# LoRA-adapted feed-forward layer followed by top-two expert feed-forward with residual

A Trainium2 kernel in raw Bass, and a series of changes to it. Each change is traced through the code, then its result is given.

The kernel runs four chunks of 512 tokens through a LoRA-adapted feed-forward layer (steps 0 to 31), then through two router-chosen experts (steps 32 to 95), and adds the residual. Each fp32 operand of the feed-forward matmuls is split into a high and a low `F32R` part, and `three` accumulates three matmuls per block into PSUM. LoRA products go through `out_ps` and `spare_ps`; the vector engine adds them to the base weights in `w_sum`, the scalar engine rounds the sum into `w_hi`, and the vector engine writes the remainder to `w_lo`. On the tensor queue `up(s)` fills one of three `hid_ps` banks and `down(s - LAG)` accumulates into `out_ps`. Each engine has its own instruction stream, and counting semaphores such as `s_prod`, `s_wsum`, `s_whi`, `s_wlo`, `s_split` and `s_down` order them.

## The inputs

The reference program's inputs, by name, type and shape:

~~~text
x: float32 [2, 1024, 256]
itok_B_0_7: int32 [2]
L0_cond_wi: float32 [1024, 256]
L0_cond_wo: float32 [256, 1024]
L0_cond_common_wi_a: float32 [16, 256]
L0_cond_common_wi_b: float32 [1024, 16]
L0_cond_common_wo_a: float32 [16, 1024]
L0_cond_common_wo_b: float32 [256, 16]
L0_cond_experts_wi_a: float32 [8, 16, 256]
L0_cond_experts_wi_b: float32 [8, 1024, 16]
L0_cond_experts_wo_a: float32 [8, 16, 1024]
L0_cond_experts_wo_b: float32 [8, 256, 16]
L0_ffn_gate_w: float32 [256, 8]
L0_ffn_w1: float32 [8, 256, 1024]
L0_ffn_b1: float32 [8, 1024]
L0_ffn_w2: float32 [8, 1024, 256]
L0_ffn_b2: float32 [8, 256]
~~~

## The kernel

This version passes the check below.

~~~python
from contextlib import ExitStack
import concourse.bass as bass
from concourse import mybir
F32 = mybir.dt.float32
F32R = mybir.dt.float32r
BF16 = mybir.dt.bfloat16
I32 = mybir.dt.int32
ALU = mybir.AluOpType
ACT = mybir.ActivationFunctionType
AX_X = mybir.AxisListType.X
P = 128
TOK = 512
LAG = 2
NH = LAG + 1
ALPHA = 2.0
TOP_K = 2
def build(nc, ids, xT, wiT, woT, lora, gate, w1, w2, b12, outT):
    D, NTOK = xT.shape
    F = wiT.shape[1]
    E = w1.shape[0]
    NB = ids.shape[1]
    KD = D // P
    FB = F // P
    CH = NTOK // NB // TOK
    NCH = NB * CH
    WCOL = 2 * KD * F
    DOWN = KD * F
    QCOL = WCOL // 4
    NQ = 4
    LR = lora.shape[1]
    G = LR // 3
    LCOL = lora.shape[2]
    assert QCOL == F and KD == 2 and FB == 8 and NB == 2 and CH == 2 and D == 2 * P
    N_COND = NCH * FB
    N_STEP = N_COND + NCH * TOP_K * FB
    def step_info(s):
        if s < N_COND:
            g, f = divmod(s, FB)
            return g, g, g // CH, 0, f, f == 0, f == FB - 1
        g, i = divmod(s - N_COND, TOP_K * FB)
        k, f = divmod(i, FB)
        return NCH + g, g, g // CH, k, f, i == 0, i == TOP_K * FB - 1
    def last_step(g):
        return FB * (g + 1) - 1 if g < NCH else N_COND + TOP_K * FB * (g - NCH + 1) - 1
    EXPERT_REGION = {(0, 0): 2, (0, 1): 0, (1, 0): 1, (1, 1): 2}
    REGION_FREE = {(0, 0): 0, (0, 1): last_step(CH - 1) + 1, (1, 0): N_COND,
                   (1, 1): last_step(NCH + CH - 1) - FB + 1}
    def region(s):
        _, _, b, k, _, _, _ = step_info(s)
        return b if s < N_COND else EXPERT_REGION[b, k]
    def up_piece(b, kd, f0, width):
        return b, kd * F + f0, width
    def down_piece(b, i):
        return b, DOWN + i * TOK, TOK
    Q, H = F // 4, F // 2
    PIECES = [up_piece(0, 0, 0, Q), up_piece(0, 1, 0, Q), up_piece(0, 0, Q, Q), up_piece(0, 1, Q, Q),
              down_piece(0, 0), up_piece(0, 0, H, H), up_piece(0, 1, H, H),
              down_piece(0, 1), down_piece(0, 2), down_piece(0, 3)]
    ROW0 = len(PIECES)
    PIECES += [up_piece(1, 0, 0, H), up_piece(1, 1, 0, H), up_piece(1, 0, H, H), up_piece(1, 1, H, H)]
    PIECES += [down_piece(1, i) for i in range(4)]
    SPARE = 2 * KD
    PIECE_BANK = [0, 1, 2, 3, SPARE, 2, 3, SPARE, 2, 3] + [SPARE] * (len(PIECES) - ROW0)
    def pieces_until(b, col, width):
        return max(n for n, (pb, at, w) in enumerate(PIECES) if pb == b and at < col + width and col < at + w) + 1
    def piece_before(n):
        return max((m for m in range(n) if PIECE_BANK[m] == PIECE_BANK[n]), default=None)
    UP_A, UP_B, DOWN_B, DOWN_A = 0, D, D + F, 2 * D + F
    LOTS = [[("A", UP_A, D), ("B", UP_B, Q)], [("B", UP_B + Q, H - Q)],
            [("B", DOWN_B, D), ("A", DOWN_A, Q)], [("B", UP_B + H, F - H)], [("A", DOWN_A + Q, F - Q)]]
    VECTOR_LOTS = (0, 1)
    def lot_cols(i):
        return slice(LOTS[i][0][1], LOTS[i][-1][1] + LOTS[i][-1][2])
    def lots_of(n):
        _, at, w = PIECES[n]
        if at < DOWN:
            a, b = (UP_A, D), (UP_B + at % F, w)
        else:
            a, b = (DOWN_A + (at - DOWN) // D * P, w // D * P), (DOWN_B, D)
        return [i for i, lot in enumerate(LOTS)
                if any(x < at + w and at < x + y for _, at, w in lot for x, y in (a, b))]
    X_AT = {2: 1, 12: 2, 18: 3}
    LORA_AT = {3: 0, 4: 1, 5: 2, 6: 3, 7: 4}
    PIECES_AT = {1: [5, 6], 2: [7], 3: [8], 4: [9]}
    PIECES_AT.update({s: [n] for s, n in zip((7, 8, 9, 10, 11, 13, 14, 15), range(ROW0, len(PIECES)))})
    EARLY_PRODUCTS = 4
    PRODUCTS_AT = {**PIECES_AT, 0: [4, 5, 6], 1: []}
    ROUTE_AT = {last_step(CH - 1) + 4: 0, last_step(NCH - 1) + 4: 1}
    QUARTER_AT = dict(zip((23, 25, 27, 29, 31, 33, 35, 37,
                           40, 42, 44, 46, 58, 60, 62, 64), range(NB * TOP_K * NQ)))
    DRAIN_AT = {last_step(g) + LAG: g for g in range(2 * NCH - 1)}
    NSUM = 3
    WARM_UP = 14
    with ExitStack() as ctx:
        def sb(name, shape, dt=F32):
            return ctx.enter_context(nc.sbuf_tensor(name, shape, dt))
        def sem(name):
            return ctx.enter_context(nc.semaphore(name))
        hid_ps = ctx.enter_context(nc.psum_tensor("hid_ps", [P, NH, TOK], F32))
        out_ps = ctx.enter_context(nc.psum_tensor("out_ps", [P, 2 * KD, TOK], F32))
        spare_ps = ctx.enter_context(nc.psum_tensor("spare_ps", [P, TOK], F32))
        x_sb = sb("x_sb", [P, KD, NTOK])
        act_hi = sb("act_hi", [P, NCH, KD, TOK], F32R)
        act_lo = sb("act_lo", [P, NCH, KD, TOK], F32R)
        w_hi = sb("w_hi", [P, 3, WCOL], F32R)
        w_lo = sb("w_lo", [P, 3, WCOL], F32R)
        stage = sb("stage", [P, NQ, QCOL])
        stage_cols = stage[:, :, :].rearrange("p q c -> p (q c)")
        w_sum = sb("w_sum", [P, NSUM, TOK])
        lora_raw = sb("lora_raw", [LR, LCOL])
        lora_st = sb("lora_st", [LR, LCOL], F32R)
        hid = sb("hid", [P, 2, TOK])
        zeros = hid[:, 0, 0:TOK // 2].bitcast(BF16)
        hid_hi = sb("hid_hi", [P, NH, TOK], F32R)
        hid_lo = sb("hid_lo", [P, NH, TOK], F32R)
        gate_sb = sb("gate_sb", [P, KD, E])
        bias_sb = sb("bias_sb", [P, NB, TOP_K, FB + KD])
        tok_sum = sb("tok_sum", [P, NCH, KD])
        rank = sb("rank", [P, E])
        logit = sb("logit", [P, E])
        neg_max = sb("neg_max", [P, 1])
        expo = sb("expo", [P, E])
        exp_sum = sb("exp_sum", [P, 1])
        prob = sb("prob", [P, E])
        key = sb("key", [P, E])
        onehot = sb("onehot", [P, E])
        small = sb("small", [P, 8])
        mix = sb("mix", [P, NB, TOP_K])
        mixed_b2 = sb("mixed_b2", [P, NB, 2, KD])
        chosen = sb("chosen", [P, NB, TOP_K], I32)
        s_gate, s_out = sem("s_gate"), sem("s_out")
        s_x0 = [sem(f"s_x0{kd}") for kd in range(KD)]
        s_x = [None] + [sem(f"s_x{c}") for c in range(1, NCH)]
        s_wi = {f0: sem(f"s_wi{f0}") for f0 in (0, Q, H)}
        s_wo = [sem(f"s_wo{h}") for h in range(2)]
        s_lora = [[sem(f"s_lora{b}{i}") for i in range(len(LOTS))] for b in range(NB)]
        s_stage = [sem(f"s_stage{q}") for q in range(NQ)]
        s_bias = [[sem(f"s_bias{b}{k}") for k in range(TOP_K)] for b in range(NB)]
        s_up = sem("s_up")
        s_down = sem("s_down")
        s_last = sem("s_last")
        s_prod = sem("s_prod")
        s_logit = sem("s_logit")
        s_hid = sem("s_hid")
        s_x0hi = sem("s_x0hi")
        s_xhi = sem("s_xhi")
        s_lhi = sem("s_lhi")
        s_whi = sem("s_whi")
        s_qhi = sem("s_qhi")
        s_chi = sem("s_chi")
        s_exp = sem("s_exp")
        s_hhi = sem("s_hhi")
        s_split = sem("s_split")
        s_wsum = sem("s_wsum")
        s_wlo = sem("s_wlo")
        s_qlo = sem("s_qlo")
        s_clo = sem("s_clo")
        s_route = sem("s_route")
        s_nmax = sem("s_nmax")
        s_pick = sem("s_pick")
        s_mix = sem("s_mix")
        s_b2 = sem("s_b2")
        s_fin = sem("s_fin")
        s_lastfin = sem("s_lastfin")
        s_x0lo = sem("s_x0lo")
        s_xlo = sem("s_xlo")
        s_llo = [[sem(f"s_llo{b}{i}") for i in range(len(LOTS))] for b in range(NB)]
        s_zero = sem("s_zero")
        s_rank = sem("s_rank")
        def f32(ap):
            return ap.bitcast(F32)
        def chunk(c):
            return slice(c * TOK, (c + 1) * TOK)
        def piece_cols(n):
            return slice(PIECES[n][1], PIECES[n][1] + PIECES[n][2])
        def piece_bank(n):
            bank = spare_ps[:, :] if PIECE_BANK[n] == SPARE else out_ps[:, PIECE_BANK[n], :]
            return bank[:, 0:PIECES[n][2]]
        def lora_lo(eng, b, i):
            for side, at, width in LOTS[i]:
                rows = slice(G, 2 * G) if side == "A" else slice(2 * G, 3 * G)
                part = lora_st[rows, at:at + width]
                yield eng, s_llo[b][i], part, lora_raw[rows, at:at + width]
        def load_x0(eng, kd):
            eng.dma_start(x_sb[:, kd, chunk(0)], xT[kd * P:(kd + 1) * P, chunk(0)]).then_inc(s_x0[kd], 16)
        def last_half(n):
            return n // 2, slice(n % 2 * TOK // 2, (n % 2 + 1) * TOK // 2)
        def store_half(eng, n):
            kd, half = last_half(n)
            cols = slice((NCH - 1) * TOK + half.start, (NCH - 1) * TOK + half.stop)
            eng.wait_ge(s_lastfin, n + 1)
            eng.dma_start(outT[kd * P:(kd + 1) * P, cols], x_sb[:, kd, cols]).then_inc(s_out, 16)
        block = ctx.enter_context(nc.Block())
        @block.sync
        def _(eng):
            def number(ap):
                return eng.value_load(ap, min_val=0, max_val=E - 1)
            def load_up(f0, f1):
                eng.dma_start(stage[:, 0:KD, f0:f1], wiT[:, f0:f1].rearrange("(k p) f -> p k f", p=P))\
                   .then_inc(s_wi[f0], 16)
            def load_down(h):
                eng.dma_start(stage[:, 2 + h, :].rearrange("p (f d) -> p f d", d=D),
                              woT[h * F // 2:(h + 1) * F // 2, :].rearrange("(f p) d -> p f d", p=P))\
                   .then_inc(s_wo[h], 16)
            def load_lora(b, i, e):
                cols = lot_cols(i)
                eng.dma_start(lora_raw[:, cols], lora[bass.ds(e, 1), :, cols].rearrange("e r c -> (e r) c"))\
                   .then_inc(s_lora[b][i], 16)
            load_up(0, Q)
            e = number(ids[0:1, 0:1])
            load_lora(0, 0, e)
            load_x0(eng, 1)
            load_lora(0, 1, e)
            load_up(Q, H)
            load_lora(0, 2, e)
            load_down(0)
            load_lora(0, 3, e)
            load_up(H, F)
            load_lora(0, 4, e)
            load_down(1)
            for c in range(1, NCH):
                eng.dma_start(x_sb[:, :, chunk(c)], xT[:, chunk(c)].rearrange("(k p) t -> p k t", p=P))\
                   .then_inc(s_x[c], 16)
            eng.dma_start(gate_sb[:, :, :], gate.rearrange("(k p) e -> p k e", p=P)).then_inc(s_gate, 16)
            e = number(ids[0:1, 1:2])
            for i in range(len(LOTS)):
                eng.wait_ge(s_llo[0][i], len(LOTS[i]))
                load_lora(1, i, e)
            quarter = 0
            for b in range(NB):
                for k in range(TOP_K):
                    eng.wait_ge(s_pick, TOP_K * b + k + 1)
                    e_bk = number(chosen[0:1, b, k:k + 1])
                    eng.dma_start(bias_sb[:, b, k, :], b12[bass.ds(e_bk, 1), :, :].rearrange("e p c -> (e p) c"))\
                       .then_inc(s_bias[b][k], 16)
                    for q in range(NQ):
                        if quarter < NQ:
                            eng.wait_ge(s_wsum, len(PIECES))
                        else:
                            eng.wait_ge(s_qlo, quarter - NQ + 1)
                        if q < 2:
                            src = w1[bass.ds(e_bk, 1), q * P:(q + 1) * P, :].rearrange("e p f -> (e p) f")
                            dst = stage[:, q, :]
                        else:
                            rows = slice((q - 2) * F // 2, (q - 1) * F // 2)
                            src = w2[bass.ds(e_bk, 1), rows, :].rearrange("e (f p) d -> p (e f) d", p=P)
                            dst = stage[:, q, :].rearrange("p (f d) -> p f d", d=D)
                        eng.dma_start(dst, src).then_inc(s_stage[q], 16)
                        quarter += 1
            for c in range(NCH - 1):
                for kd in range(KD):
                    eng.wait_ge(s_fin, KD * c + kd + 1)
                    eng.dma_start(outT[kd * P:(kd + 1) * P, chunk(c)], x_sb[:, kd, chunk(c)]).then_inc(s_out, 16)
            for n in range(0, 2 * KD, 2):
                store_half(eng, n)
            eng.wait_ge(s_out, 16 * ((NCH - 1) * KD + 2 * KD))
        @block.gpsimd
        def _(eng):
            last = []
            def after_last(s, count):
                if last:
                    eng.wait_ge(*last[0])
                last[:] = [(s, count)]
            for e in range(E):
                after_last(s_rank, e + 1)
                eng.memset(rank[:, e:e + 1], float(E - e)).then_inc(s_rank, 1)
            def x_lo(c):
                after_last(s_xlo, c)
                eng.wait_ge(s_xhi, c)
                eng.tensor_tensor(act_lo[:, c, :, :], x_sb[:, :, chunk(c)], f32(act_hi[:, c, :, :]),
                                  ALU.subtract).then_inc(s_xlo, 1)
            def factors_lo(b, i):
                eng.wait_ge(s_lhi, len(LOTS) * b + i + 1)
                for n, (_, s, part, raw) in enumerate(lora_lo(eng, b, i)):
                    after_last(s, n + 1)
                    eng.tensor_tensor(part, raw, f32(part), ALU.subtract).then_inc(s, 1)
            for i in range(len(LOTS)):
                if i not in VECTOR_LOTS:
                    factors_lo(0, i)
            for s in range(N_COND):
                if s in LORA_AT:
                    factors_lo(1, LORA_AT[s])
                if s in X_AT:
                    x_lo(X_AT[s])
        @block.scalar
        def _(eng):
            def x0_hi(kd):
                eng.wait_ge(s_x0[kd], 16)
                eng.activation(act_hi[:, 0, kd, :], x_sb[:, kd, chunk(0)], ACT.Copy).then_inc(s_x0hi, 1)
            def x_hi(c):
                eng.wait_ge(s_x[c], 16)
                eng.activation(act_hi[:, c, :, :], x_sb[:, :, chunk(c)], ACT.Copy).then_inc(s_xhi, 1)
            def lora_hi(b, i):
                eng.wait_ge(s_lora[b][i], 16)
                if b:
                    eng.wait_ge(s_prod, max(n for n in range(ROW0) if i in lots_of(n)) + 1)
                eng.activation(lora_st[:, lot_cols(i)], lora_raw[:, lot_cols(i)], ACT.Copy).then_inc(s_lhi, 1)
            def piece_hi(n):
                eng.wait_ge(s_wsum, n + 1)
                b, _, width = PIECES[n]
                eng.activation(w_hi[:, b, piece_cols(n)], w_sum[:, n % NSUM, 0:width], ACT.Copy).then_inc(s_whi, 1)
            def hidden(s):
                g, c, b, k, f, _, _ = step_info(s)
                eng.wait_ge(s_up, s + 1)
                if s < N_COND:
                    if s >= NH:
                        eng.wait_ge(s_down, s - NH + 1)
                    eng.activation(hid_hi[:, s % NH, :], hid_ps[:, s % NH, :], ACT.Relu).then_inc(s_hid, 1)
                else:
                    eng.wait_ge(s_split, s - 1)
                    if f == 0:
                        eng.wait_ge(s_bias[b][k], 16)
                    eng.activation(hid[:, s % 2, :], hid_ps[:, s % NH, :], ACT.Gelu,
                                   bias=bias_sb[:, b, k, f:f + 1]).then_inc(s_hid, 1)
            def cond_out(g):
                eng.wait_ge(s_down, last_step(g) + 1)
                for kd in range(KD):
                    eng.activation(act_hi[:, g, kd, :], out_ps[:, KD * (g % 2) + kd, :], ACT.Copy,
                                   accum_out=tok_sum[:, g, kd:kd + 1]).then_inc(s_chi, 1)
            def router_exp(b):
                eng.wait_ge(s_nmax, b + 1)
                eng.activation(expo[:, :], logit[:, :], ACT.Exp, bias=neg_max[:, 0:1],
                               accum_out=exp_sum[:, 0:1]).then_inc(s_exp, 1)
            def quarter_hi(n):
                e, q = divmod(n, NQ)
                b, k = divmod(e, TOP_K)
                eng.wait_ge(s_stage[q], 16 * (e + 1))
                if q == 0:
                    eng.wait_ge(s_down, REGION_FREE[b, k])
                scale = 1.0
                if q >= 2:
                    eng.wait_ge(s_mix, TOP_K * b + k + 1)
                    scale = mix[:, b, k:k + 1]
                eng.activation(w_hi[:, EXPERT_REGION[b, k], q * QCOL:(q + 1) * QCOL], stage[:, q, :], ACT.Copy,
                               scale=scale).then_inc(s_qhi, 1)
            load_x0(eng, 0)
            x0_hi(0)
            lora_hi(0, 0)
            x0_hi(1)
            lora_hi(0, 1)
            lora_hi(0, 2)
            for n in range(3):
                piece_hi(n)
            lora_hi(0, 3)
            piece_hi(3)
            for s in range(N_STEP):
                hidden(s)
                if s == 0:
                    piece_hi(4)
                    lora_hi(0, 4)
                for n in PIECES_AT.get(s, ()):
                    piece_hi(n)
                if s in X_AT:
                    x_hi(X_AT[s])
                if s in LORA_AT:
                    lora_hi(1, LORA_AT[s])
                if s in DRAIN_AT and DRAIN_AT[s] < NCH:
                    cond_out(DRAIN_AT[s])
                if s in ROUTE_AT:
                    router_exp(ROUTE_AT[s])
                if s in QUARTER_AT:
                    quarter_hi(QUARTER_AT[s])
            for n in range(1, 2 * KD, 2):
                store_half(eng, n)
        @block.tensor
        def _(eng):
            def three(out, w, a, start, stop, w_lo_ready=None):
                (w_h, w_l), (a_h, a_l) = w, a
                eng.matmul(out, w_h, a_h, start=start, stop=False)
                eng.matmul(out, w_h, a_l, start=False, stop=False)
                if w_lo_ready:
                    eng.wait_ge(*w_lo_ready)
                return eng.matmul(out, w_l, a_h, start=False, stop=stop)
            def lora_product(n):
                b, at, width = PIECES[n]
                out = piece_bank(n)
                for i in lots_of(n):
                    eng.wait_ge(s_llo[b][i], len(LOTS[i]))
                if piece_before(n) is not None:
                    eng.wait_ge(s_wsum, piece_before(n) + 1)
                if at < DOWN:
                    kd, f0 = divmod(at, F)
                    ins = eng.matmul(out, lora_st[:, UP_A + kd * P:UP_A + (kd + 1) * P],
                                     lora_st[:, UP_B + f0:UP_B + f0 + width], start=True, stop=True)
                else:
                    for j in range(width // D):
                        f = (at - DOWN) // D + j
                        ins = eng.matmul(out[:, j * D:(j + 1) * D], lora_st[:, DOWN_A + f * P:DOWN_A + (f + 1) * P],
                                         lora_st[:, DOWN_B:DOWN_B + D], start=True, stop=True)
                ins.then_inc(s_prod, 1)
            def up(s):
                g, c, b, k, f, first, _ = step_info(s)
                if s >= NH:
                    eng.wait_ge(s_split if s - NH < N_COND else s_hid, s - NH + 1)
                if s < N_COND:
                    if f == 0 and c:
                        eng.wait_ge(s_xlo, c)
                    if c % CH == 0 and s:
                        eng.wait_ge(s_wlo, pieces_until(b, F + f * P, P))
                else:
                    if first:
                        eng.wait_ge(s_clo, KD * (c + 1))
                    if f == 0 and c % CH == 0:
                        eng.wait_ge(s_qlo, NQ * (TOP_K * b + k) + 2)
                r = region(s)
                for kd in range(KD):
                    if s == 0:
                        eng.wait_ge(s_x0lo, kd + 1)
                        eng.wait_ge(s_whi, kd + 1)
                    cols = slice(kd * F + f * P, kd * F + (f + 1) * P)
                    ins = three(hid_ps[:, s % NH, :], (w_hi[:, r, cols], w_lo[:, r, cols]),
                                (act_hi[:, c, kd, :], act_lo[:, c, kd, :]), kd == 0, kd == KD - 1,
                                (s_wlo, kd + 1) if s == 0 else None)
                ins.then_inc(s_up, 1)
            def down(s, blocks=range(KD)):
                g, c, b, k, f, first, last = step_info(s)
                eng.wait_ge(s_split, s + 1)
                if s < N_COND:
                    if c % CH == 0:
                        eng.wait_ge(s_wlo, pieces_until(b, DOWN + f * D, D))
                elif f % (FB // 2) == 0 and c % CH == 0:
                    eng.wait_ge(s_qlo, NQ * (TOP_K * b + k) + 3 + f // (FB // 2))
                r = region(s)
                for kd in blocks:
                    bank = KD * (g % 2) + kd
                    if first:
                        if g < 2:
                            eng.wait_ge(s_wsum, max(n for n in range(ROW0) if PIECE_BANK[n] == bank) + 1)
                        elif g - 2 < NCH:
                            eng.wait_ge(s_clo, KD * (g - 2) + kd + 1)
                        else:
                            eng.wait_ge(s_fin, KD * (g - 2 - NCH) + kd + 1)
                    cols = slice(DOWN + f * D + kd * P, DOWN + f * D + (kd + 1) * P)
                    ins = three(out_ps[:, bank, :], (w_hi[:, r, cols], w_lo[:, r, cols]),
                                (hid_hi[:, s % NH, :], hid_lo[:, s % NH, :]), first, last)
                if last and g == 2 * NCH - 1:
                    ins.then_inc(s_last, 1)
                elif kd == KD - 1:
                    ins.then_inc(s_down, 1)
            def router_logits(b):
                if b == 0:
                    eng.wait_ge(s_gate, 16)
                eng.wait_ge(s_wsum, len(PIECES))
                eng.wait_ge(s_chi, KD * CH * (b + 1))
                if b:
                    eng.wait_ge(s_nmax, b)
                n = 0
                for c in range(CH * b, CH * (b + 1)):
                    for kd in range(KD):
                        ins = eng.matmul(spare_ps[:, 0:E], tok_sum[:, c, kd:kd + 1].to_broadcast([P, P]),
                                         gate_sb[:, kd, :], start=(n == 0), stop=(n == CH * KD - 1))
                        n += 1
                ins.then_inc(s_logit, 1)
            def warm_up(count):
                for _ in range(count):
                    eng.matmul(hid_ps[:, 0, :], zeros[:, 0:P], zeros, start=True, stop=True)
            eng.wait_ge(s_zero, 1)
            warm_up(WARM_UP)
            for n in range(EARLY_PRODUCTS):
                lora_product(n)
            for s in range(N_STEP):
                up(s)
                if s >= LAG:
                    down(s - LAG)
                for n in PRODUCTS_AT.get(s, ()):
                    lora_product(n)
                if s in ROUTE_AT:
                    router_logits(ROUTE_AT[s])
            for kd in range(KD):
                for s in range(N_STEP - LAG, N_STEP):
                    down(s, [kd])
        @block.vector
        def _(eng):
            def factors_lo(b, i):
                eng.wait_ge(s_lhi, len(LOTS) * b + i + 1)
                for _, s, part, raw in lora_lo(eng, b, i):
                    eng.tensor_tensor(part, raw, f32(part), ALU.subtract).then_inc(s, 1)
            def x0_lo(kd):
                eng.wait_ge(s_x0hi, kd + 1)
                eng.tensor_tensor(act_lo[:, 0, kd, :], x_sb[:, kd, chunk(0)], f32(act_hi[:, 0, kd, :]),
                                  ALU.subtract).then_inc(s_x0lo, 1)
            def piece_sum(n):
                b, at, width = PIECES[n]
                if b == 0:
                    if at < DOWN:
                        eng.wait_ge(s_wi[at % F], 16)
                    else:
                        eng.wait_ge(s_wo[(at - DOWN) // QCOL], 16)
                eng.wait_ge(s_prod, n + 1)
                if n >= NSUM:
                    eng.wait_ge(s_wlo, n - NSUM + 1)
                eng.scalar_tensor_tensor(out=w_sum[:, n % NSUM, 0:width], in0=piece_bank(n), scalar=ALPHA,
                                         in1=stage_cols[:, piece_cols(n)], op0=ALU.mult, op1=ALU.add)\
                   .then_inc(s_wsum, 1)
            def piece_lo(n):
                b, _, width = PIECES[n]
                cols = piece_cols(n)
                eng.wait_ge(s_whi, n + 1)
                eng.tensor_tensor(w_lo[:, b, cols], w_sum[:, n % NSUM, 0:width], f32(w_hi[:, b, cols]),
                                  ALU.subtract).then_inc(s_wlo, 1)
            def make_pieces(lot):
                for n in lot:
                    piece_sum(n)
                for n in lot:
                    piece_lo(n)
            def split(s):
                eng.wait_ge(s_hid, s + 1)
                lo, hi = hid_lo[:, s % NH, :], hid_hi[:, s % NH, :]
                if s >= NH:
                    eng.wait_ge(s_down, s - NH + 1)
                if s < N_COND:
                    ins = eng.scalar_tensor_tensor(out=lo, in0=hid_ps[:, s % NH, :], scalar=0.0, in1=f32(hi),
                                                   op0=ALU.max, op1=ALU.subtract)
                else:
                    eng.tensor_copy(hi, hid[:, s % 2, :]).then_inc(s_hhi, 1)
                    eng.wait_ge(s_hhi, s - N_COND + 1)
                    ins = eng.tensor_tensor(lo, hid[:, s % 2, :], f32(hi), ALU.subtract)
                ins.then_inc(s_split, 1)
            def cond_lo(g):
                for kd in range(KD):
                    eng.wait_ge(s_chi, KD * g + kd + 1)
                    eng.tensor_tensor(act_lo[:, g, kd, :], out_ps[:, KD * (g % 2) + kd, :],
                                      f32(act_hi[:, g, kd, :]), ALU.subtract).then_inc(s_clo, 1)
            def result(g):
                c = g - NCH
                b = c // CH
                eng.wait_ge(s_down, last_step(g) + 1)
                for kd in range(KD):
                    eng.wait_ge(s_b2, 2 * (b + 1))
                    eng.scalar_tensor_tensor(out=x_sb[:, kd, chunk(c)], in0=out_ps[:, KD * (g % 2) + kd, :],
                                             scalar=mixed_b2[:, b, 1, kd:kd + 1], in1=x_sb[:, kd, chunk(c)],
                                             op0=ALU.add, op1=ALU.add).then_inc(s_fin, 1)
            def quarter_lo(n):
                e, q = divmod(n, NQ)
                b, k = divmod(e, TOP_K)
                cols = slice(q * QCOL, (q + 1) * QCOL)
                r = EXPERT_REGION[b, k]
                eng.wait_ge(s_qhi, n + 1)
                if q < 2:
                    ins = eng.tensor_tensor(w_lo[:, r, cols], stage[:, q, :], f32(w_hi[:, r, cols]), ALU.subtract)
                else:
                    ins = eng.scalar_tensor_tensor(out=w_lo[:, r, cols], in0=stage[:, q, :],
                                                   scalar=mix[:, b, k:k + 1], in1=f32(w_hi[:, r, cols]),
                                                   op0=ALU.mult, op1=ALU.subtract)
                ins.then_inc(s_qlo, 1)
            links = [0]
            def link(ins):
                links[0] += 1
                ins.then_inc(s_route, 1)
                eng.wait_ge(s_route, links[0])
            max1, key1, max2, key2, inv, pair, inv_pair = (small[:, i:i + 1] for i in range(7))
            def router_start(b):
                eng.wait_ge(s_logit, b + 1)
                if b:
                    eng.wait_ge(s_exp, b)
                link(eng.tensor_scalar(logit[:, :], spare_ps[:, 0:E], 1.0 / (CH * TOK), None, ALU.mult))
                link(eng.tensor_reduce(max1, logit[:, :], AX_X, ALU.max))
                eng.tensor_scalar(neg_max[:, :], max1, -1.0, None, ALU.mult).then_inc(s_nmax, 1)
            def router_softmax(b):
                eng.wait_ge(s_exp, b + 1)
                link(eng.reciprocal(inv, exp_sum[:, :]))
                link(eng.tensor_scalar(prob[:, :], expo[:, :], inv, None, ALU.mult))
            def pick(b, k, top, top_key):
                link(eng.tensor_reduce(top, prob[:, :], AX_X, ALU.max))
                link(eng.scalar_tensor_tensor(out=key[:, :], in0=prob[:, :], scalar=top, in1=rank[:, :],
                                              op0=ALU.is_equal, op1=ALU.mult))
                link(eng.tensor_reduce(top_key, key[:, :], AX_X, ALU.max))
                eng.tensor_scalar(chosen[:, b, k:k + 1], top_key, -1.0, float(E), ALU.mult, ALU.add)\
                   .then_inc(s_pick, 1)
            def router_pick_first(b):
                if b == 0:
                    eng.wait_ge(s_rank, E)
                pick(b, 0, max1, key1)
                link(eng.tensor_scalar(onehot[:, :], rank[:, :], key1, None, ALU.is_equal))
                link(eng.scalar_tensor_tensor(out=prob[:, :], in0=onehot[:, :], scalar=-2.0, in1=prob[:, :],
                                              op0=ALU.mult, op1=ALU.add))
            def router_pick_second(b):
                pick(b, 1, max2, key2)
            def router_mix(b):
                link(eng.tensor_tensor(pair, max1, max2, ALU.add))
                link(eng.reciprocal(inv_pair, pair))
                eng.tensor_tensor(mix[:, b, 0:1], max1, inv_pair, ALU.mult).then_inc(s_mix, 1)
                eng.tensor_tensor(mix[:, b, 1:2], max2, inv_pair, ALU.mult).then_inc(s_mix, 1)
            def mix_b2(b):
                eng.wait_ge(s_mix, TOP_K * (b + 1))
                for k in range(TOP_K):
                    eng.wait_ge(s_bias[b][k], 16)
                eng.tensor_scalar(mixed_b2[:, b, 0, :], bias_sb[:, b, 0, FB:FB + KD], mix[:, b, 0:1], None,
                                  ALU.mult).then_inc(s_b2, 1)
                eng.wait_ge(s_b2, 2 * b + 1)
                eng.scalar_tensor_tensor(out=mixed_b2[:, b, 1, :], in0=bias_sb[:, b, 1, FB:FB + KD],
                                         scalar=mix[:, b, 1:2], in1=mixed_b2[:, b, 0, :],
                                         op0=ALU.mult, op1=ALU.add).then_inc(s_b2, 1)
            eng.memset(zeros, 0.0).then_inc(s_zero, 1)
            x0_lo(0)
            factors_lo(0, 0)
            x0_lo(1)
            factors_lo(0, 1)
            for n in range(NSUM):
                piece_sum(n)
            piece_lo(0)
            piece_lo(1)
            piece_sum(3)
            piece_lo(2)
            piece_lo(3)
            make_pieces((4,))
            route_parts = (router_softmax, router_pick_first, router_pick_second, router_mix, mix_b2)
            for s in range(N_STEP):
                if s in ROUTE_AT:
                    router_start(ROUTE_AT[s])
                split(s)
                make_pieces(PIECES_AT.get(s, ()))
                if s in DRAIN_AT:
                    g = DRAIN_AT[s]
                    cond_lo(g) if g < NCH else result(g)
                for at, b in ROUTE_AT.items():
                    if s - at in (0, 1):
                        for part in (route_parts[:2], route_parts[2:4])[s - at]:
                            part(b)
                    if s - at == 5:
                        mix_b2(b)
                if s in QUARTER_AT:
                    quarter_lo(QUARTER_AT[s])
            for n in range(2 * KD):
                kd, half = last_half(n)
                cols = slice((NCH - 1) * TOK + half.start, (NCH - 1) * TOK + half.stop)
                eng.wait_ge(s_last, kd + 1)
                eng.scalar_tensor_tensor(out=x_sb[:, kd, cols], in0=out_ps[:, KD * ((2 * NCH - 1) % 2) + kd, half],
                                         scalar=mixed_b2[:, NB - 1, 1, kd:kd + 1], in1=x_sb[:, kd, cols],
                                         op0=ALU.add, op1=ALU.add).then_inc(s_lastfin, 1)
def kernel(**inputs):
    import numpy as np
    import concourse.bacc as bacc
    from concourse.bass_utils import run_bass_kernel_spmd
    a = {name: np.asarray(v) for name, v in inputs.items()}
    x = a["x"]
    NB, S, D = x.shape
    E, _, F = a["L0_ffn_w1"].shape
    def t(v):
        return np.swapaxes(v, -1, -2)
    def factors(common, own):
        rows = np.concatenate([np.broadcast_to(common, (E,) + common.shape), own], axis=1)
        return np.concatenate([rows] * 3, axis=1)
    lora = np.concatenate([
        factors(a["L0_cond_common_wi_a"], a["L0_cond_experts_wi_a"]),
        factors(t(a["L0_cond_common_wi_b"]), t(a["L0_cond_experts_wi_b"])),
        factors(t(a["L0_cond_common_wo_b"]), t(a["L0_cond_experts_wo_b"])),
        factors(a["L0_cond_common_wo_a"], a["L0_cond_experts_wo_a"]),
    ], axis=2)
    arrays = {
        "ids": a["itok_B_0_7"].reshape(1, NB),
        "xT": t(x.reshape(NB * S, D)),
        "wiT": t(a["L0_cond_wi"]),
        "woT": t(a["L0_cond_wo"]),
        "lora": lora,
        "gate": a["L0_ffn_gate_w"],
        "w1": a["L0_ffn_w1"],
        "w2": a["L0_ffn_w2"],
        "b12": np.concatenate([t(a["L0_ffn_b1"].reshape(E, F // P, P)), t(a["L0_ffn_b2"].reshape(E, D // P, P))],
                              axis=2),
    }
    nc = bacc.Bacc("TRN2", target_bir_lowering=False, num_devices=1)
    given, args = {}, []
    for name, v in arrays.items():
        v = np.ascontiguousarray(v)
        given[f"in_{name}"] = v
        args.append(nc.dram_tensor(f"in_{name}", v.shape, mybir.dt.from_np(v.dtype), kind="ExternalInput").ap())
    outT = nc.dram_tensor("outT", (D, NB * S), F32, kind="ExternalOutput").ap()
    build(nc, *args, outT)
    r = run_bass_kernel_spmd(nc, [given], core_ids=[0])
    return t(r.results[0]["outT"]).reshape(NB, S, D)
~~~

## The check

Each version is built for the chip and then run in the instruction-level simulator with its race detector on. The run must end, and the outputs must be finite and agree with the reference within bounds. A version can fail by a data race (a PSUM bank conflict among them), a semaphore race, a deadlock, NaN or inf, wrong values, a read of memory that it has not written, or a refusal by the build. The simulator fills memory that was never written with NaN and refuses most reads of bytes that still belong to an earlier tile.

## Change 1, to the kernel above

~~~diff
--- before.py
+++ after.py
@@ -368,8 +368,6 @@
                 (w_h, w_l), (a_h, a_l) = w, a
                 eng.matmul(out, w_h, a_h, start=start, stop=False)
                 eng.matmul(out, w_h, a_l, start=False, stop=False)
-                if w_lo_ready:
-                    eng.wait_ge(*w_lo_ready)
                 return eng.matmul(out, w_l, a_h, start=False, stop=stop)
             def lora_product(n):
                 b, at, width = PIECES[n]
@@ -395,7 +393,7 @@
                 if s < N_COND:
                     if f == 0 and c:
                         eng.wait_ge(s_xlo, c)
-                    if c % CH == 0 and s:
+                    if c % CH == 0:
                         eng.wait_ge(s_wlo, pieces_until(b, F + f * P, P))
                 else:
                     if first:
~~~

The change removes the wait inside `three` before the low-weight matmul and has `up(0)` wait on `s_wlo` for `pieces_until` before its first matmul. Two things are to be checked: whether the `s_wlo` count awaited in `up(0)` covers the `w_lo` columns read for both `kd`, and whether `piece_lo(0)` and `piece_lo(1)` can finish using only tensor work issued before `up(0)`.

At step 0, `step_info` gives b = 0 and f = 0, so the new wait evaluates `pieces_until(0, 1024, 128)`. Of the row's pieces only piece 1, columns 1024 to 1279, overlaps 1024 to 1151, so the count is 2. The matmuls read `w_lo` columns 0 to 127 for `kd` 0, inside piece 0, and 1024 to 1151 for `kd` 1, inside piece 1. Only `piece_lo` raises `s_wlo`, in the order 0, 1, 2, 3, and the Trainium skill's PSUM page states that VectorE's queue is strict FIFO. A count of 2 covers both reads.

Ahead of `piece_lo(1)`, `piece_sum(0)` to `piece_sum(2)` need `s_prod` 1 to 3. `EARLY_PRODUCTS` puts products 0 to 3 before `up(0)`; they wait on `s_llo[0][0]` and `s_llo[0][1]`, raised by `factors_lo` earlier on the vector queue. `piece_lo(0)` and `piece_lo(1)` need `s_whi` 1 and 2, from `piece_hi`, which needs `s_wsum` 1 and 2. The scalar instructions in front of `piece_hi(0)` wait only on loads. Nothing in this chain uses a result of `up(0)`.

Verdict: it passes the check.

Result: the version passed the check.

## Change 2, to the kernel above

~~~diff
--- before.py
+++ after.py
@@ -84,7 +84,7 @@
     PIECES_AT = {1: [5, 6], 2: [7], 3: [8], 4: [9]}
     PIECES_AT.update({s: [n] for s, n in zip((7, 8, 9, 10, 11, 13, 14, 15), range(ROW0, len(PIECES)))})
     EARLY_PRODUCTS = 4
-    PRODUCTS_AT = {**PIECES_AT, 0: [4, 5, 6], 1: []}
+    PRODUCTS_AT = {**PIECES_AT, 0: [4], 1: [5, 6]}
     ROUTE_AT = {last_step(CH - 1) + 4: 0, last_step(NCH - 1) + 4: 1}
     QUARTER_AT = dict(zip((23, 25, 27, 29, 31, 33, 35, 37,
                            40, 42, 44, 46, 58, 60, 62, 64), range(NB * TOP_K * NQ)))
@@ -412,7 +412,7 @@
                                 (act_hi[:, c, kd, :], act_lo[:, c, kd, :]), kd == 0, kd == KD - 1,
                                 (s_wlo, kd + 1) if s == 0 else None)
                 ins.then_inc(s_up, 1)
-            def down(s, blocks=range(KD)):
+            def down(s):
                 g, c, b, k, f, first, last = step_info(s)
                 eng.wait_ge(s_split, s + 1)
                 if s < N_COND:
@@ -421,7 +421,7 @@
                 elif f % (FB // 2) == 0 and c % CH == 0:
                     eng.wait_ge(s_qlo, NQ * (TOP_K * b + k) + 3 + f // (FB // 2))
                 r = region(s)
-                for kd in blocks:
+                for kd in range(KD):
                     bank = KD * (g % 2) + kd
                     if first:
                         if g < 2:
@@ -433,9 +433,9 @@
                     cols = slice(DOWN + f * D + kd * P, DOWN + f * D + (kd + 1) * P)
                     ins = three(out_ps[:, bank, :], (w_hi[:, r, cols], w_lo[:, r, cols]),
                                 (hid_hi[:, s % NH, :], hid_lo[:, s % NH, :]), first, last)
-                if last and g == 2 * NCH - 1:
-                    ins.then_inc(s_last, 1)
-                elif kd == KD - 1:
+                    if s == N_STEP - 1:
+                        ins.then_inc(s_last, 1)
+                if s < N_STEP - 1:
                     ins.then_inc(s_down, 1)
             def router_logits(b):
                 if b == 0:
@@ -466,9 +466,8 @@
                     lora_product(n)
                 if s in ROUTE_AT:
                     router_logits(ROUTE_AT[s])
-            for kd in range(KD):
-                for s in range(N_STEP - LAG, N_STEP):
-                    down(s, [kd])
+            for s in range(N_STEP - LAG, N_STEP):
+                down(s)
         @block.vector
         def _(eng):
             def factors_lo(b, i):
~~~

The change moves `lora_product` 5 and 6 after `up(1)` and runs each of the last two `down` steps over both blocks in turn. Two things are to be checked: whether `s_last` reaches `kd + 1` only once the `out_ps` bank read for that `kd` is complete, and whether every wait ahead of products 5 and 6 on the tensor queue can be met without them.

At step 95 the increment of `s_last` stands inside `for kd in range(KD)`, so block 0's last matmul makes it 1 and block 1's makes it 2. Group 7 uses bank 2 + `kd`, and the final vector loop reads that bank after `eng.wait_ge(s_last, kd + 1)`. The group's other matmuls into the bank, from `down(80)` on, come earlier on the queue, and the Trainium skill's TensorE page states that matmuls complete in program order. At count 1 bank 2 is complete, and block 1 writes bank 3 only. `s_down` receives 95 increments; the largest wait, in `split(95)`, is 93, supplied by steps 0 to 92 inside the main loop.

Ahead of products 5 and 6 stand products 0 to 3, which wait on `s_llo[0][0]` and `s_llo[0][1]`, then `up(0)`, product 4 and `up(1)`. `up(0)` needs `s_wlo` 1 and 2, and `up(1)` needs `pieces_until(0, 1152, 128)`, which is 2. `piece_lo(1)` needs only products 0 to 2 through `piece_sum`. Product 4 needs `s_llo[0][2]`, from gpsimd after `lora_hi(0, 2)`. Since 1 < `NH`, `up(1)` has no `s_split` wait. None of these needs product 5 or 6.

Verdict: it passes the check.

Result: the version passed the check.

## Change 3, on top of change 2

~~~diff
--- before.py
+++ after.py
@@ -368,8 +368,6 @@
                 (w_h, w_l), (a_h, a_l) = w, a
                 eng.matmul(out, w_h, a_h, start=start, stop=False)
                 eng.matmul(out, w_h, a_l, start=False, stop=False)
-                if w_lo_ready:
-                    eng.wait_ge(*w_lo_ready)
                 return eng.matmul(out, w_l, a_h, start=False, stop=stop)
             def lora_product(n):
                 b, at, width = PIECES[n]
@@ -395,7 +393,7 @@
                 if s < N_COND:
                     if f == 0 and c:
                         eng.wait_ge(s_xlo, c)
-                    if c % CH == 0 and s:
+                    if c % CH == 0:
                         eng.wait_ge(s_wlo, pieces_until(b, F + f * P, P))
                 else:
                     if first:
~~~

The change drops the wait between matmuls in `three` and makes `up(0)` wait on `s_wlo` at its start, as the other steps below `N_COND` with `c % CH == 0` do. Two things are to be checked: whether the vector queue can reach `piece_lo(1)` with only the `EARLY_PRODUCTS` issued, and whether `pieces_until(b, F + f * P, P)` at step 0 counts every piece whose `w_lo` columns `up(0)` reads.

On the vector queue, `x0_lo` and `factors_lo` for lots 0 and 1 follow the `zeros` memset and need only `s_x0hi` and `s_lhi`, which the scalar engine raises from loaded data. `piece_sum(0)` to `piece_sum(2)` then need `s_prod` 1 to 3, and `piece_lo(0)` and `piece_lo(1)` need `s_whi` 1 and 2. Products 0 to 3 are issued ahead of `up(0)` and wait on `s_llo[0][0]` at 2 and `s_llo[0][1]` at 1, both raised by those `factors_lo` calls. `piece_hi(0)` and `piece_hi(1)` need `s_wsum` 1 and 2. Product 4 follows `up(0)`, but `piece_sum(4)`, which needs it, stands after `piece_lo(3)`. The queue therefore reaches `piece_lo(1)`.

With b = 0 and f = 0 the call is `pieces_until(0, 1024, 128)`. Piece 1 starts at 1024 and is 256 wide; piece 3 starts at 1280 and piece 6 at 1536, so the count is 2. `up(0)` reads columns 0 to 127 from piece 0 and 1024 to 1151 from piece 1. The in-order `piece_lo` calls make 2 mean that both are written.

Verdict: it passes the check.

Result: the version passed the check.
